# Per-tile spreading of the closing residual, layer norm and output store over the routed-expert block loop, with the pipeline one group longer

A Trainium2 kernel in raw Bass, reviewed for correctness before it was run.

## The reference

~~~python
import numpy as np
import jax
import jax.numpy as jnp
def _softmax(x, axis=-1):
    return jax.nn.softmax(x, axis=axis)
def _gelu(x):
    return jax.nn.gelu(x, approximate=True)
def _silu(x):
    return jax.nn.silu(x)
def _sigmoid(x):
    return jax.nn.sigmoid(x)
def _layernorm(x, axis=-1, eps=1e-05):
    m = jnp.mean(x, axis=axis, keepdims=True)
    v = jnp.var(x, axis=axis, keepdims=True)
    return (x - m) / jnp.sqrt(v + eps)
def _scatter_add(tgt, idx, src, axis=0):
    return tgt.at[idx].add(src)
def _segment_sum(src, seg, n):
    return jax.ops.segment_sum(src, seg, n)
kernel_name = 'mk_seq_postln_d1_jaxref_r8_88af9b'
def setup_inputs(seed: int=0):
    np.random.seed(seed)
    _w = jnp.asarray
    def _L0_attn_setup():
        import jax, jax.numpy as jnp
        import numpy as np
        N_HEADS = 16
        MODEL_DIM = 128
        INPUT_DIM = 128
        HEAD_DIM = MODEL_DIM // N_HEADS
        key = jax.random.key(seed)
        k_x, k_wq, k_bq, k_wo, k_bo = jax.random.split(key, 5)
        B, S = (2, 256)
        x = jax.random.normal(k_x, (B, S, INPUT_DIM), dtype=jnp.float32)
        lim1 = 1.0 / np.sqrt(INPUT_DIM)
        w_qkv = jax.random.uniform(k_wq, (INPUT_DIM, 3 * MODEL_DIM), minval=-lim1, maxval=lim1, dtype=jnp.float32)
        b_qkv = jax.random.uniform(k_bq, (3 * MODEL_DIM,), minval=-lim1, maxval=lim1, dtype=jnp.float32)
        lim2 = 1.0 / np.sqrt(MODEL_DIM)
        w_out = jax.random.uniform(k_wo, (MODEL_DIM, MODEL_DIM), minval=-lim2, maxval=lim2, dtype=jnp.float32)
        b_out = jax.random.uniform(k_bo, (MODEL_DIM,), minval=-lim2, maxval=lim2, dtype=jnp.float32)
        return {'x': x, 'w_qkv': w_qkv, 'b_qkv': b_qkv, 'w_out': w_out, 'b_out': b_out}
    _L0_attn_in = _L0_attn_setup()
    def _L0_ffn_setup():
        import jax, jax.numpy as jnp
        import numpy as np
        D_MODEL, FF_DIM = (128, 256)
        N_SHARED, N_ROUTED, TOP_K = (1, 8, 2)
        BATCH, SEQ = (2, 256)
        key = jax.random.key(seed)
        ks = jax.random.split(key, 8)
        init = lambda k, shape: jax.random.normal(k, shape, jnp.float32) * 0.02
        x = jax.random.normal(ks[0], (BATCH, SEQ, D_MODEL), jnp.float32)
        Wg = init(ks[1], (D_MODEL, N_ROUTED))
        Ws1 = init(ks[2], (D_MODEL, FF_DIM))
        Ws3 = init(ks[3], (D_MODEL, FF_DIM))
        Ws2 = init(ks[4], (FF_DIM, D_MODEL))
        We1 = init(ks[5], (N_ROUTED, D_MODEL, FF_DIM))
        We3 = init(ks[6], (N_ROUTED, D_MODEL, FF_DIM))
        We2 = init(ks[7], (N_ROUTED, FF_DIM, D_MODEL))
        return {'x': x, 'Wg': Wg, 'Ws1': Ws1, 'Ws3': Ws3, 'Ws2': Ws2, 'We1': We1, 'We3': We3, 'We2': We2}
    _L0_ffn_in = _L0_ffn_setup()
    _d = {'L0_attn_x': _L0_attn_in['x'], 'L0_attn_w_qkv': _L0_attn_in['w_qkv'], 'L0_attn_b_qkv': _L0_attn_in['b_qkv'], 'L0_attn_w_out': _L0_attn_in['w_out'], 'L0_attn_b_out': _L0_attn_in['b_out'], 'L0_ffn_Wg': _L0_ffn_in['Wg'], 'L0_ffn_Ws1': _L0_ffn_in['Ws1'], 'L0_ffn_Ws3': _L0_ffn_in['Ws3'], 'L0_ffn_Ws2': _L0_ffn_in['Ws2'], 'L0_ffn_We1': _L0_ffn_in['We1'], 'L0_ffn_We3': _L0_ffn_in['We3'], 'L0_ffn_We2': _L0_ffn_in['We2']}
    _x0 = _d['L0_attn_x']
    _d['L0_attn_x'] = jax.random.normal(jax.random.fold_in(jax.random.key(seed), 1), (8, 512, 128), dtype=_x0.dtype)
    del _x0
    return _d
def reference(L0_attn_x, L0_attn_w_qkv, L0_attn_b_qkv, L0_attn_w_out, L0_attn_b_out, L0_ffn_Wg, L0_ffn_Ws1, L0_ffn_Ws3, L0_ffn_Ws2, L0_ffn_We1, L0_ffn_We3, L0_ffn_We2):
    def _L0_attn_ref(x, w_qkv, b_qkv, w_out, b_out):
        import jax, jax.numpy as jnp
        import numpy as np
        N_HEADS = 16
        MODEL_DIM = 128
        INPUT_DIM = 128
        HEAD_DIM = MODEL_DIM // N_HEADS
        B, S, _ = x.shape
        qkv = x @ w_qkv + b_qkv
        qkv = qkv.reshape(B, N_HEADS, S, 3 * HEAD_DIM)
        q, k, v = jnp.split(qkv, 3, axis=-1)
        scale = 1.0 / np.sqrt(HEAD_DIM).astype(np.float32)
        scores = jnp.einsum('bhqd,bhkd->bhqk', q, k) * scale
        attn = jax.nn.softmax(scores, axis=-1)
        vals = jnp.einsum('bhqk,bhkd->bhqd', attn, v)
        vals = vals.transpose(0, 2, 1, 3).reshape(B, S, N_HEADS * HEAD_DIM)
        return vals @ w_out + b_out
    def _L0_ffn_ref(x, Wg, Ws1, Ws3, Ws2, We1, We3, We2):
        import jax, jax.numpy as jnp
        import numpy as np
        D_MODEL, FF_DIM = (128, 256)
        N_SHARED, N_ROUTED, TOP_K = (1, 8, 2)
        BATCH, SEQ = (2, 256)
        B, S, d = x.shape
        E = Wg.shape[1]
        xf = x.reshape(-1, d)
        T = xf.shape[0]
        gates = jax.nn.sigmoid(xf @ Wg)
        vals, idx = jax.lax.top_k(gates, TOP_K)
        vals = vals / vals.sum(axis=-1, keepdims=True)
        w = jnp.zeros((T, E), x.dtype).at[jnp.arange(T)[:, None], idx].add(vals)
        shared = jax.nn.silu(xf @ Ws1) * (xf @ Ws3) @ Ws2
        h = jax.nn.silu(jnp.einsum('td,edf->tef', xf, We1)) * jnp.einsum('td,edf->tef', xf, We3)
        routed = jnp.einsum('tef,efd,te->td', h, We2, w)
        out = (shared + routed) / (N_SHARED + TOP_K)
        return out.reshape(B, S, d)
    x = L0_attn_x
    x = _layernorm(x + _L0_attn_ref(x, L0_attn_w_qkv, L0_attn_b_qkv, L0_attn_w_out, L0_attn_b_out), axis=-1)
    x = _layernorm(x + _L0_ffn_ref(x, L0_ffn_Wg, L0_ffn_Ws1, L0_ffn_Ws3, L0_ffn_Ws2, L0_ffn_We1, L0_ffn_We3, L0_ffn_We2), axis=-1)
    return x
_drawn_inputs = setup_inputs
def setup_inputs(seed=0):
    import zlib
    import numpy as np
    out = dict(_drawn_inputs(seed))
    spreads = {}
    factors = {'L0_attn_w_qkv': 3.569,
     'L0_attn_b_qkv': 6.055,
     'L0_attn_w_out': 3.353,
     'L0_ffn_Wg': 8.0,
     'L0_ffn_Ws1': 8.0,
     'L0_ffn_Ws3': 8.0,
     'L0_ffn_Ws2': 8.0,
     'L0_ffn_We1': 8.0,
     'L0_ffn_We3': 8.0,
     'L0_ffn_We2': 8.0}
    for name, (base, spread) in spreads.items():
        noise = np.random.default_rng([zlib.crc32(name.encode()), seed]).standard_normal(out[name].shape)
        drawn = base * np.exp(spread * noise) if base else spread * noise
        out[name] = jnp.asarray(drawn.astype(out[name].dtype))
    for name, factor in factors.items():
        out[name] = (out[name] * factor).astype(out[name].dtype)
    return out
~~~

## The kernel before

This version passed the check below.

Parts that the change does not touch are left out, as marked.

~~~python
from contextlib import ExitStack
import concourse.bass as bass
from concourse import mybir
F32 = mybir.dt.float32
F32R = mybir.dt.float32r
BF16 = mybir.dt.bfloat16
I32 = mybir.dt.int32
ALU = mybir.AluOpType
ACT = mybir.ActivationFunctionType
AX = mybir.AxisListType
P = 128
EPS = 1e-5
TOP_K = 2
class Jobs:
    def __init__(self, batches):
        self.quads = 4 * batches
        self.batches = batches
        self.index = {}
        n = 0
        for s in range(-4, self.quads + 4):
            for at in range(8):
                for kind in self.at(s // 4, s % 4, at):
# ... lines 23 to 53 left out
def layer(nc, x, w_qkv, b_qkv, w_out, b_out, wg, ws1, ws3, ws2, we1, we3, we2, out):
    B, S, D = x.shape
    E, _, F = we1.shape
    NC = 16
    HD = D // NC
    NCH = S // P
    QUADS = B * S // P
    TILES = QUADS
    SCALE = 1.0 / float(HD) ** 0.5
    KR = 9 * HD
    PR = 3 * HD
    K_ROWS = [(0, 0, 3), (PR, 1, 3), (PR + 2 * HD, 0, 1), (2 * PR, 2, 3), (2 * PR + HD, 0, 2)]
    STACK_DMAS = 3 + len(K_ROWS)
    KM = KR + 2
    NE = E + 1
    SLOTS = TILES * TOP_K + E
    ROW = D + 2
    NFC = F // P
    NBUF = 8
    assert SLOTS % NBUF == 0 and SLOTS % 8 == 0
    jobs = Jobs(B)
    SETUP_STEPS = 4
    CLEARS = 7
    ALONE = (mybir.EngineType.Pool, mybir.EngineType.SP)
    ctx = ExitStack()
    with ctx:
        def sb(name, shape, dt=F32):
            return ctx.enter_context(nc.sbuf_tensor(name, shape, dt))
        def psum(name, shape):
            return ctx.enter_context(nc.psum_tensor(name, shape, F32))
        def sem(name):
            return ctx.enter_context(nc.semaphore(name))
        parts_dram = nc.dram_tensor("parts_dram", (2, 2, 4, 3, P, 32), BF16).ap()
        x1_dram = nc.dram_tensor("x1_dram", (TILES * P, D), F32).ap()
        slots_dram = nc.dram_tensor("slots_dram", (SLOTS * P, ROW), F32).ap()
        y2_dram = nc.dram_tensor("y2_dram", (1 + TILES * P * TOP_K, D), F32).ap()
# ... lines 90 to 209 left out
        CLEARED = 16 * (SLOTS // 8)
        CONSTS = 11
        high_done = sem("high_done")
        low_done = sem("low_done")
        SPLITS = [(QUADS - 2, at) for at in (1, 3, 5, 7)] + [(QUADS - 1, at) for at in (1, 3, 5, 6, 7)]
        ROUTE_STEPS = 44
        CHOSEN = 14
        PLACED = 38
        def need(eng, s, value):
            if isinstance(value, int) and value <= 0:
                return
            eng.wait_ge(s, value)
            if not isinstance(value, int) and eng.engine in ALONE:
                eng.sem_inc(passed, 1)
# ... lines 224 to 227 left out
        def routing(b):
            return not isinstance(b, int) or 2 <= b <= B
        def run_stages(eng, stage):
            for s in range(-4, 8):
                stage(s // 4, s % 4)
# ... lines 233 to 237 left out
        def choose(dve, b, at):
# ... lines 239 to 243 left out
            if at == 0:
                dve.tensor_scalar(tmp[:], ge[:], 1.0, None, ALU.add).then_inc(route_step, 1)
                done(1)
                dve.reciprocal(g[:], tmp[:]).then_inc(route_step, 1)
# ... lines 248 to 258 left out
            elif at == 3:
                done(6)
                dve.tensor_tensor(hot[:, 0], experts, per_tile(pick[:]), ALU.is_equal).then_inc(route_step, 1)
                done(7)
                dve.scalar_tensor_tensor(g2[:], hot[:, 0], -2.0, g[:], ALU.mult, ALU.add).then_inc(route_step, 1)
            elif at == 4:
                done(8)
# ... lines 266 to 274 left out
            elif at == 6:
                done(12)
                dve.tensor_tensor(hot[:, 1], experts, per_tile(pick[:]), ALU.is_equal).then_inc(route_step, 1)
                done(13)
                dve.tensor_tensor(both[:], hot[:, 0], hot[:, 1], ALU.add).then_inc(route_step, 1)
            else:
                dve.tensor_tensor(tot[:], top[:, 0, :], top[:, 1, :], ALU.add).then_inc(route_step, 1)
                done(15)
                dve.reciprocal(tot[:], tot[:]).then_inc(route_step, 1)
                done(16)
                need(dve, scattered, CLEARED + 16 * NCH * TOP_K * b)
                dve.scalar_tensor_tensor(rows[:, :, :, D + 1].rearrange("p t j -> p j t"), top[:],
                                         1.0 / (1 + TOP_K), tot[:, None, :].broadcast_to([P, TOP_K, NCH]),
                                         ALU.mult, ALU.mult).then_inc(route_step, 1)
        def read_counts(dve, b, bank, read):
            dve.wait_ge(route_step, ROUTE_STEPS * b + 17)
# ... lines 291 to 300 left out
        def place(dve, b, at):
# ... lines 302 to 307 left out
            if at == 0:
# ... lines 309 to 312 left out
                dve.tensor_tensor(fits[:], per_expert(room[:]), limits[:, None, :].broadcast_to([P, E, NCH]),
                                  ALU.add).then_inc(route_step, 1)
                done(19)
                dve.tensor_tensor(held2[:], held[:], cum[:, :, NCH - 1], ALU.add).then_inc(route_step, 1)
                done(21)
                dve.tensor_tensor(fits[:], per_expert(held2[:]), fits[:], ALU.is_gt).then_inc(route_step, 1)
                done(22)
                dve.tensor_reduce(more[:], fits[:], AX.X, ALU.add).then_inc(route_step, 1)
                dve.tensor_tensor(cum[:], cum[:], count[:], ALU.subtract).then_inc(route_step, 1)
            elif at == 1:
# ... lines 323 to 325 left out
                done(24)
                dve.tensor_tensor(cum[:], cum[:], per_expert(held[:]), ALU.add).then_inc(route_step, 1)
                done(25)
                dve.tensor_scalar(ends[:], ends[:], end[:, 0:1], None, ALU.add).then_inc(route_step, 1)
                done(26)
                dve.tensor_tensor(pos[:], before[:], cum[:].rearrange("p e t -> p t e"), ALU.add) \
                   .then_inc(route_step, 1)
            elif at == 2:
# ... lines 334 to 340 left out
                done(30)
                dve.tensor_tensor(pos[:], pos[:], by_tile(shift[:]), ALU.add).then_inc(route_step, 1)
                done(31)
                dve.tensor_tensor(shift2[:], shift2[:], shift[:], ALU.subtract).then_inc(route_step, 1)
            elif at == 3:
                done(33)
                dve.tensor_tensor(tmp[:], tmp[:], by_tile(shift2[:]), ALU.mult).then_inc(route_step, 1)
                done(34)
                dve.tensor_tensor(pos[:], pos[:], tmp[:], ALU.add).then_inc(route_step, 1)
                done(35)
                dve.tensor_tensor(sel[:], hot[:], pos[:, None].broadcast_to([P, TOP_K, NCH, E]), ALU.mult) \
                   .then_inc(route_step, 1)
                done(36)
                dve.tensor_reduce(slot[:], sel[:], AX.X, ALU.add).then_inc(route_step, 1)
                done(37)
                dve.tensor_copy(slot_i[:], slot[:]).then_inc(route_step, 1)
            else:
                dve.scalar_tensor_tensor(shift2[:], more[:], 0.0, shift2[:], ALU.is_gt, ALU.mult) \
                   .then_inc(route_step, 1)
                done(39)
                dve.tensor_tensor(shift[:], shift[:], shift2[:], ALU.add).then_inc(route_step, 1)
                dve.scalar_tensor_tensor(room[:], more[:], float(P), room[:], ALU.mult, ALU.add) \
                   .then_inc(route_step, 1)
                dve.tensor_copy(held[:], held2[:]).then_inc(route_step, 1)
                dve.tensor_copy(end[:], ends[:, E - 1:E]).then_inc(route_step, 1)
                dve.tensor_copy(all_ends[:, bass.ds(b, 1), :], ends[:, None, :]).then_inc(route_step, 1)
                done(ROUTE_STEPS)
        def copy_rows(pool, b):
# ... lines 369 to 374 left out
            need(pool, rows_done, 3 * (b + 1))
            pool.tensor_scalar(ids_i[:], ids_i[:], NCH * P * TOP_K, None, ALU.add).then_inc(ids_done, 1)
        def scatter_rows(pool, b, tiles):
            need(pool, route_step, ROUTE_STEPS * b + PLACED)
            for t in tiles:
                for j in range(TOP_K):
                    pool.indirect_dma_start(slots_dram, bass.IndirectOffsetOnAxis(ap=slot_i[:, j, t:t + 1], axis=0),
                                            rows[:, t, j, :], None).then_inc(scattered, 16)
        def count_rows(pe, bank):
            both_flat = both[:].rearrange("p t e -> p (t e)")
            pe.matmul(bank[:, 0:NCH * E], lower[:], both_flat, start=True, stop=True)
            return pe.matmul(bank[:, NCH * E:2 * NCH * E], ones[:], both_flat, start=True, stop=True)
        def pe_job(pe, kind, b, i):
# ... lines 388 to 429 left out
            elif kind == "gate":
                for c in range(NCH):
                    ins = pe.matmul(shared[:, c * E:(c + 1) * E], x1T[:, c * P:(c + 1) * P], w_g[:],
                                    start=True, stop=True)
            ins.then_inc(job_ready, 1)
        def act_job(act, kind, b, i):
            q = 4 * b + i
# ... lines 437 to 439 left out
            elif kind == "qkv":
# ... lines 441 to 447 left out
                if has(b, i, 1):
                    need(act, v_ready, q + 1)
                    last = act.activation(v_raw[:].rearrange("p h c d -> p (h c d)"), shared[:, 2 * P:3 * P],
                                          ACT.Copy)
                last.then_inc(job_read, 1)
            elif kind == "oT":
                act.activation(valsT[:], shared[:], ACT.Copy).then_inc(job_read, 1)
            elif kind == "x1T":
                act.activation(x1T[:], shared[:], ACT.Copy).then_inc(job_read, 1)
            elif kind == "gate":
                need(act, route_step, ROUTE_STEPS * (b - 2) + 1)
                act.activation(ge[:].rearrange("p t e -> p (t e)"), shared[:, 0:NCH * E], ACT.Exp,
                               scale=-1.0).then_inc(job_read, 1)
        def dve_job(dve, kind, b, i):
            q = 4 * b + i
# ... lines 463 to 474 left out
            elif kind == "mT":
                need(dve, m_loaded, 32 * (q + 1))
                dve.tensor_scalar(m2[:, 0, :], shared[0:16, 0:P], -1.0, None, ALU.mult).then_inc(msplit_step, 1)
                need(dve, msplit_step, q + 2)
                dve.scalar_tensor_tensor(m2[:, 1, :], shared[0:16, 0:P], -1.0, m2[:, 0, :], ALU.mult,
# ... lines 480 to 485 left out
        def statistics(dve, b, at):
            if at == 1:
                dve.wait_ge(job_read, jobs.number("proj", b, 2) + 1)
            if at in (1, 3):
                for c in range(at - 1, at + 1):
                    dve.bn_stats(stats[:, c, :], res[:, c, :]).then_inc(stats_done, 1)
            if at == 5:
                dve.wait_ge(stats_done, NCH * b)
                dve.sem_inc(passed, 1)
                for c in range(NCH):
                    dve.bn_aggr(mv[:, c, :], stats[:, c, :]).then_inc(mv_done, 1)
        def normalize(dve, b, at):
            if at == 1:
# ... lines 499 to 501 left out
            if at in (1, 3):
# ... lines 503 to 505 left out
                if at == 3:
                    ins.then_inc(x1_done, 1)
        def deviation(pool, b):
            need(pool, mv_done, NCH * b)
            pool.tensor_scalar(veps[:], mv[:, :, 1], EPS, None, ALU.add).then_inc(veps_done, 1)
            need(pool, veps_done, b)
            pool.tensor_tensor(rstd[:], veps[:], half[:], ALU.pow).then_inc(rstd_done, 1)
# ... lines 513 to 525 left out
        def load_x1(sp, n):
            sp.dma_start(xsum[:, n].rearrange("p c d -> p (c d)"), x1_rows[n]).then_inc(x1_loaded[n], 16)
        xT_ready = sem("xT_ready")
        xT_high_done = sem("xT_high_done")
# ... lines 530 to 532 left out
        def turn_x(pe, b):
            pe.wait_ge(x1_loaded[b], 16)
            need(pe, xT_low_done, b)
            for c in range(NCH):
                ins = pe.transpose(xT_bank[:, c * P:(c + 1) * P], xsum[:, b, c, :], ident[:])
            ins.then_inc(xT_ready, 1)
        def x_high(act, b):
            act.wait_ge(xT_ready, b + 1)
# ... lines 541 to 546 left out
        def attention_sync(sp):
            sp.dma_start(w_raw[:], w_qkv.rearrange("i (c k d) -> i c k d", k=3, d=HD)).then_inc(qkv_loaded, 16)
            def load_x(b, i):
                if has(b, i, 2):
                    bb, ii = (b, i - 2) if i > 1 else (b - 1, i + 2)
                    need(sp, job_ready, jobs.number("xT", bb, ii) + 1)
                sp.dma_start(xin[:, i % 2, :], x_rows[bass.ds((4 * b + i + 4) * P, P), :]).then_inc(x_loaded[i % 2], 16)
            load_x(-1, 0)
            load_x(-1, 1)
# ... lines 556 to 615 left out
        def attention_gpsimd(pool):
# ... lines 617 to 627 left out
            def clear_slots(n):
                pool.wait_ge(blank_done, 2)
                pool.dma_start(slots_dram[n * 8 * P:(n + 1) * 8 * P, :].rearrange("(p r) d -> p r d", p=P),
                               blank[:, None, :].broadcast_to([P, 8, ROW])).then_inc(scattered, 16)
            def stage(b, i):
                q = 4 * b + i
# ... lines 634 to 650 left out
                if has(b, i, 1):
# ... lines 652 to 654 left out
                    pool.tensor_tensor(v[:, (i + 1) % 2, :, :, 0:HD], v_raw[:],
                                       bv[:, None].broadcast_to([P, 4, NCH, HD]), ALU.add).then_inc(v_ready, 1)
                if routing(b) and i == 0:
                    copy_rows(pool, b - 2)
# ... lines 659 to 670 left out
            def routing_constants():
# ... lines 672 to 681 left out
                pool.tensor_copy(iota_e[:], iota_i[:]).then_inc(const_done, 1)
                pool.tensor_scalar(limits[:], iota_i[:, 0:NCH], float(P), None, ALU.mult).then_inc(const_done, 1)
                pool.memset(after_tile0[:, :, 0:1], 0.0).then_inc(const_done, 1)
            run_stages(pool, stage)
        def attention_scalar(act):
            act.wait_ge(qkv_loaded, 16)
            act.activation(wk[:].rearrange("p (d c) -> p c d", d=HD), w_raw[:, :, 1, :], ACT.Copy).then_inc(wk_done, 1)
            def stage(b, i):
# ... lines 690 to 696 left out
                for j in range(4):
                    for u in range(2):
                        for c in range(2):
                            if has(b, i, 0):
# ... lines 701 to 703 left out
                                act.activation(prob[:, i % 2, j, 2 * u + c, :], scoreB[:, c], ACT.Exp,
                                               scale=SCALE).then_inc(exp_done, 1)
                        for kind in jobs.at(b, i, 2 * j + u):
                            if kind not in ("valsT", "proj", "mT", "counts"):
# ... lines 708 to 766 left out
        def attention_tensor(pe):
            pe.wait_ge(setup, 2)
            def stage(b, i):
# ... lines 770 to 772 left out
                def score_a(at, c):
                    if has(b, i, 2):
# ... lines 775 to 779 left out
                        if c == 1:
                            ins.then_inc(a_ready, 1)
                def score_b(at, c):
                    if has(b, i, 0):
# ... lines 784 to 787 left out
                        pe.matmul(scoreB[:, c], ks[0:KM, i, j, kc * P:(kc + 1) * P], qs[0:KM, i, j, :],
                                  start=True, stop=True).then_inc(b_ready, 1)
                for at in range(8):
                    j, u = at // 2, at % 2
# ... lines 792 to 799 left out
                    if u == 1 and has(b, i, -1):
# ... lines 801 to 807 left out
                        if j == 3:
                            ins.then_inc(pv_done, 1)
            run_stages(pe, stage)
        late = prob[:, 1].rearrange("p h c t -> p (h c t)")
# ... lines 812 to 846 left out
        BESIDE = {0: ("counts", "valsT"), 1: ("oT",), 2: ("proj",), 7: ("x1T",), 8: ("gate",)}
        COUNT_AT, OWNER_AT = 16, 24
        STAGE_OF = {"counts": 1, "valsT": 1, "oT": 1, "proj": 2, "x1T": 3, "gate": 3}
# ... lines 850 to 852 left out
        STEPS = 4 * B
        G = SLOTS // NBUF
# ... lines 855 to 859 left out
        routed = sem("routed")
        block_loaded = [sem(f"block_loaded{n}") for n in range(NBUF)]
        siluT_done = sem("siluT_done")
        gatedT_done = sem("gatedT_done")
# ... lines 864 to 871 left out
        gT_ready = sem("gT_ready")
        gT_copied = sem("gT_copied")
        y_ready = sem("y_ready")
        y_done = sem("y_done")
        y_stored = [sem(f"y_stored{n}") for n in range(NBUF)]
        yb_loaded = [sem(f"yb_loaded{r}") for r in range(2)]
        pair_done = sem("pair_done")
        z_done = sem("z_done")
        fstats_done = sem("fstats_done")
        fmv_done = sem("fmv_done")
        fve_done = sem("fve_done")
        frs_done = sem("frs_done")
        fmr_done = sem("fmr_done")
        norm_done = sem("norm_done")
        out_stored = [sem(f"out_stored{r}") for r in range(2)]
        def last(n):
            return int(isinstance(n, int) and n == B - 1)
        def run_blocks(eng, block):
            def group(k):
                for r in range(NBUF):
                    block(k, r)
            for k in range(3):
                group(k)
            with eng.Fori(3, G - 1) as k:
                group(k)
            for k in range(G - 1, G + 2):
                group(k)
        def ends_batch(k, back):
            return not isinstance(k, int) or 0 <= k - back < B
        def exists(k, r, back=0):
            return not isinstance(k, int) or 0 <= NBUF * k + r - back < SLOTS
        hT = scoreA[:].rearrange("p a b x -> p (a b) x")
        ys_bank = scoreB[:, 1]
        def moe_gpsimd(pool):
            pool.wait_ge(pv_done, QUADS)
            pool.iota(block_no_i[:], pattern=[[0, 1]], base=0, channel_multiplier=1).then_inc(late_const, 1)
            pool.memset(turn[:], 1.0).then_inc(late_const, 1)
            pool.wait_ge(late_const, 2)
            pool.tensor_copy(block_no[:], block_no_i[:]).then_inc(late_const, 1)
            pool.memset(turn[:, :, E - 1:E], float(1 - E)).then_inc(late_const, 1)
            deviation(pool, B)
            scatter_rows(pool, B - 2, range(NCH))
            copy_rows(pool, B - 1)
            scatter_rows(pool, B - 1, range(NCH))
            def final_deviation(n):
                need(pool, fmv_done, 4 * n + 4)
                need(pool, norm_done, n)
                pool.tensor_scalar(fve[:], fmv[:, :, 1], EPS, None, ALU.add).then_inc(fve_done, 1)
                pool.tensor_scalar(fneg[:], fmv[:, :, 0], -1.0, None, ALU.mult).then_inc(fve_done, 1)
                need(pool, fve_done, 2 * (n + 1))
                pool.tensor_tensor(frs[:], fve[:], half[:], ALU.pow).then_inc(frs_done, 1)
                need(pool, frs_done, n + 1)
                pool.tensor_tensor(fmr[:], fneg[:], frs[:], ALU.mult).then_inc(fmr_done, 1)
            def block(k, r):
                n = NBUF * k + r
                if r == 0 and ends_batch(k, 3):
                    final_deviation(k - 3)
                if not exists(k, r):
                    return
                need(pool, block_loaded[r], 16 * (k + 1))
                need(pool, y_done, n + 1)
                pool.indirect_dma_start(y2_dram, bass.IndirectOffsetOnAxis(ap=eb[:, r, D:D + 1].bitcast(I32), axis=0),
                                        yo[:, r, :], None, bounds_check=TOP_K * TILES * P, oob_is_err=False) \
                    .then_inc(y_stored[r], 16)
            run_blocks(pool, block)
        def moe_sync(sp):
            store_x1(sp, B)
            sp.wait_ge(x1_stored, 64 * B)
            load_x1(sp, B - 1)
            sp.wait_ge(scattered, CLEARED + 16 * TILES * TOP_K)
            def load_pairs(n):
                if not last(n):
                    need(sp, pair_done, n)
                sp.dma_start(yb[:, last(n)].rearrange("p c j d -> p (c j d)"),
                             y2_rows[n] if isinstance(n, int) else y2_rows[bass.ds(n, 1)].rearrange("b p x -> (b p) x")) \
                  .then_inc(yb_loaded[last(n)], 16)
            def store_out(n):
                need(sp, norm_done, n + 1)
                sp.dma_start(out_rows[n] if isinstance(n, int) else out_rows[bass.ds(n, 1)].rearrange("b p x -> (b p) x"),
                             z[:, last(n)].rearrange("p c d -> p (c d)")).then_inc(out_stored[last(n)], 16)
            def block(k, r):
                n = NBUF * k + r
                if exists(k, r) or k == G:
                    need(sp, y_stored[r], 16 * k)
                if exists(k, r):
                    sp.dma_start(eb[:, r, :], slots_dram[bass.ds(n * P, P), :]).then_inc(block_loaded[r], 16)
                if r == NBUF - 1 and ends_batch(k, 2):
                    load_pairs(k - 2)
                if r == NBUF - 1 and ends_batch(k, 3):
                    store_out(k - 3)
            run_blocks(sp, block)
            sp.wait_ge(out_stored[0], 16 * (B - 1))
            sp.wait_ge(out_stored[1], 16)
        def moe_vector(dve):
            def beside(n):
                if n == 0:
                    read_counts_job(dve, B)
                    dve_job(dve, "valsT", B, 1)
                elif n in (1, 2):
                    place(dve, B - 2, n - 1)
                elif n == 3:
                    dve_job(dve, "proj", B, 2)
                    statistics(dve, B, 1)
                elif n == 4:
                    statistics(dve, B, 3)
                    statistics(dve, B, 5)
                elif n == 5:
                    place(dve, B - 2, 2)
                elif n == 6:
                    normalize(dve, B, 1)
                    normalize(dve, B, 3)
# ... lines 983 to 995 left out
                elif n == OWNER_AT - 1:
                    dve.wait_ge(late_const, 4)
                    dve.scalar_tensor_tensor(passed_ends[:], all_ends[:], block_no[:, 0:1], turn[:], ALU.is_le,
                                             ALU.mult).then_inc(owner_done, 1)
                    dve.wait_ge(owner_done, 1)
                    dve.tensor_reduce(owner[:], passed_ends[:].rearrange("p b e -> p (b e)"), AX.X, ALU.add) \
                       .then_inc(owner_done, 1)
                elif n == OWNER_AT + 1:
                    dve.wait_ge(owner_ready, 1)
                    dve.tensor_copy(owner_i[0:1, :], late_owner).then_inc(routed, 1)
            def add_shared(b):
                dve.wait_ge(ys_ready, b + 1)
                dve.scalar_tensor_tensor(xsum[:, b], ys_bank.rearrange("p (c d) -> p c d", d=D), 1.0 / (1 + TOP_K),
                                         xsum[:, b], ALU.mult, ALU.add).then_inc(sum_done, 1)
            for n in range(STEPS):
                b, c = n // 4, n % 4
                if c == 0 and b >= 2:
                    add_shared(b - 2)
                if c % 2:
                    need(dve, ys_ready, b - 1)
                    dve.wait_ge(siluT_done, 2 * b + c // 2 + 1)
                    dve.wait_ge(hT_ready, n + 1)
                    dve.tensor_tensor(gatedT_shared[:, b % 2, c // 2, :], hT[:, c], silu_shared[:, c // 2, :],
                                      ALU.mult).then_inc(gatedT_done, 1)
                if c == 2 and b + 1 < B:
                    x_low(dve, b + 1)
                beside(n)
            def ebT_lows(r, n):
                need(dve, ebT_high_done, n + 1)
                need(dve, h_ready, n - 1)
                dve.tensor_tensor(ebT_low[:, r % 2, 0:P], scoreA[:, 1, r % 2, 0:P],
                                  ebT_high[:, r % 2, 0:P].bitcast(F32), ALU.subtract).then_inc(ebT_low_done, 1)
            add_shared(B - 2)
            add_shared(B - 1)
            ebT_lows(0, 0)
            ebT_lows(1, 1)
            def add_pair(n):
                to = z[:, last(n)]
                if last(n):
                    dve.wait_ge(yb_loaded[1], 16)
                else:
                    need(dve, yb_loaded[0], 16 * (n + 1))
                    need(dve, out_stored[0], 16 * n)
                pairs = yb[:, last(n)]
                dve.tensor_tensor(to, pairs[:, :, 0, :], pairs[:, :, 1, :], ALU.add).then_inc(pair_done, 1)
                dve.wait_ge(pair_done, n + 1)
                dve.tensor_tensor(to, to, xsum[:, n] if isinstance(n, int) else
                                  xsum[:, bass.ds(n, 1)].rearrange("p b c d -> p (b c) d"), ALU.add).then_inc(z_done, 1)
            def final_statistics(n):
                dve.wait_ge(z_done, n + 1)
                for c in range(4):
                    dve.bn_stats(fst[:, c, :], z[:, last(n), c, :]).then_inc(fstats_done, 1)
            def final_mean(n):
                dve.wait_ge(fstats_done, 4 * n + 4)
                need(dve, fmr_done, n)
                dve.sem_inc(passed, 1)
                for c in range(4):
                    dve.bn_aggr(fmv[:, c, :], fst[:, c, :]).then_inc(fmv_done, 1)
            dve.wait_ge(sum_done, B)
            def block(k, r):
                n = NBUF * k + r
                if r == 0 and ends_batch(k, 3):
                    final_mean(k - 3)
                if r == NBUF - 2 and ends_batch(k, 2):
                    add_pair(k - 2)
                if r == NBUF - 1 and ends_batch(k, 2):
                    final_statistics(k - 2)
                if exists(k, r):
                    dve.wait_ge(silu_done, n + 1)
                    need(dve, gT_ready, n - 1)
                    dve.tensor_tensor(gated[:, r % 2, :], scoreA[:, 0, r % 2, F:2 * F], silu[:, r % 2, :], ALU.mult) \
                       .then_inc(gated_done, 1)
                if exists(k, r, 1):
                    dve.wait_ge(gT_ready, n)
                    need(dve, y_ready, n - 2)
                    dve.tensor_copy(gatedT[:, (r - 1) % 2, :], pvp[:, 0:F]).then_inc(gT_copied, 1)
                if exists(k, r, -2):
                    ebT_lows(r + 2, n + 2)
            run_blocks(dve, block)
        def moe_scalar(act):
            for n in range(STEPS):
                b, c = n // 4, n % 4
                if c % 2 == 0:
                    act.wait_ge(hT_ready, n + 1)
                    need(act, gatedT_done, 2 * (b - 1) + c // 2 + 1)
                    act.activation(silu_shared[:, c // 2, :], hT[:, c], ACT.Silu).then_inc(siluT_done, 1)
                if c == 1 and b + 1 < B:
                    x_high(act, b + 1)
                for kind in BESIDE.get(n, ()):
                    if kind in ("oT", "x1T", "gate"):
                        act_job(act, kind, B, STAGE_OF[kind])
            def ebT_highs(r, n):
                act.wait_ge(ebT_ready, n + 1)
                need(act, h_ready, n - 1)
                act.activation(ebT_high[:, r % 2, 0:P], scoreA[:, 1, r % 2, 0:P], ACT.Copy).then_inc(ebT_high_done, 1)
            ebT_highs(0, 0)
            ebT_highs(1, 1)
            def final_normalize(n):
                need(act, fmr_done, n + 1)
                for c in range(4):
                    at = z[:, last(n), c, :]
                    ins = act.activation(at, at, ACT.Identity, scale=frs[:, c:c + 1], bias=fmr[:, c:c + 1])
                ins.then_inc(norm_done, 1)
            def block(k, r):
                n = NBUF * k + r
                if r == NBUF // 2 and ends_batch(k, 3):
                    final_normalize(k - 3)
                if exists(k, r):
                    act.wait_ge(h_ready, n + 1)
                    need(act, gated_done, n - 1)
                    act.activation(silu[:, r % 2, :], scoreA[:, 0, r % 2, 0:F], ACT.Silu).then_inc(silu_done, 1)
                if exists(k, r, 2):
                    c = (r - 2) % NBUF
                    act.wait_ge(y_ready, n - 1)
                    need(act, y_stored[c], 16 * (k if r >= 2 else k - 1))
                    act.activation(yo[:, c, :], scoreB[:, r % 2, 0:D], ACT.Copy,
                                   scale=eb[:, c, D + 1:D + 2]).then_inc(y_done, 1)
                if exists(k, r, -2):
                    ebT_highs(r + 2, n + 2)
            run_blocks(act, block)
        def moe_tensor(pe):
            registers = [pe.alloc_register(f"expert{n}") for n in range(4)]
            def load_expert(k, r):
                if exists(k, r):
                    pe.reg_load(registers[r % 4], owner_i[0:1, bass.ds(NBUF * k + r, 1)])
            def expert(r):
                return pe.snap(registers[r % 4], min_val=0, max_val=E - 1)
            w13_parts = [w[:].rearrange("p e k f -> p (e k f)") for w in (w13_high, w13_low)]
            w2_flat = w2[:].rearrange("p e c d -> p (e c d)")
            def beside(n):
                for kind in BESIDE.get(n, ()):
                    pe_job(pe, kind, B, STAGE_OF[kind])
                if n == COUNT_AT:
                    pe.wait_ge(job_read, jobs.total)
                    pe.wait_ge(route_step, ROUTE_STEPS * (B - 1) + CHOSEN)
                    count_rows(pe, shared).then_inc(counts_ready, 1)
                if n == OWNER_AT:
                    pe.wait_ge(counts_read, 1)
                    pe.wait_ge(owner_done, 2)
                    pe.transpose(late_owner, owner[:, 0:1], ident[:]).then_inc(owner_ready, 1)
            def shared_results(b, tiles):
# ... lines 1137 to 1139 left out
                for t in tiles:
                    for f in range(NFC):
                        ins = pe.matmul(ys_bank[:, t * P:(t + 1) * P],
                                        gatedT_shared[:, b % 2, f, t * P:(t + 1) * P], w2[:, E, f, :],
                                        start=(f == 0), stop=(f == NFC - 1))
                if tiles[-1] == NCH - 1:
                    ins.then_inc(ys_ready, 1)
            pe.wait_ge(low_done, NE)
            for n in range(STEPS):
# ... lines 1149 to 1155 left out
                pe.matmul(hT[:, c], low, ebT_high[:, b % 2, :], start=False, stop=False)
                pe.matmul(hT[:, c], high, ebT_low[:, b % 2, :], start=False, stop=True).then_inc(hT_ready, 1)
                if c == 0 and b + 1 < B:
                    turn_x(pe, b + 1)
# ... lines 1160 to 1162 left out
            def turn_block(k, r, n):
                pe.wait_ge(block_loaded[r % NBUF], 16 * (k + r // NBUF + 1))
                pe.transpose(scoreA[:, 1, r % 2, 0:P], eb[:, r % NBUF, 0:D], ident[:]).then_inc(ebT_ready, 1)
            shared_results(B - 1, range(NCH))
            pe.wait_ge(routed, 1)
# ... lines 1168 to 1170 left out
            def block(k, r):
                n = NBUF * k + r
                if exists(k, r):
                    e = expert(r)
                    pe.wait_ge(ebT_low_done, n + 1)
                    high, low = (w[:, bass.ds(e * 2 * F, 2 * F)] for w in w13_parts)
                    h = scoreA[:, 0, r % 2, :]
                    pe.matmul(h, ebT_high[:, r % 2, 0:P], high, start=True, stop=False)
                    pe.matmul(h, ebT_high[:, r % 2, 0:P], low, start=False, stop=False)
                    pe.matmul(h, ebT_low[:, r % 2, 0:P], high, start=False, stop=True).then_inc(h_ready, 1)
                    load_expert(k, r + 1)
                if exists(k, r, 1):
                    pe.wait_ge(gated_done, n)
                    need(pe, gT_copied, n - 1)
                    for c in range(NFC):
                        ins = pe.transpose(pvp[:, c * P:(c + 1) * P], gated[:, (r - 1) % 2, c * P:(c + 1) * P],
                                           ident[:])
                    ins.then_inc(gT_ready, 1)
                if exists(k, r, 2):
                    e = expert(r - 2)
                    if not exists(k, r, 1):
                        pe.wait_ge(gT_copied, n - 1)
                    if not exists(k, r):
                        pe.wait_ge(y_done, n - 3)
                    y = scoreB[:, r % 2, 0:D]
                    for c in range(NFC):
                        ins = pe.matmul(y, gatedT[:, r % 2, c * P:(c + 1) * P],
                                        w2_flat[:, bass.ds(e * NFC * D + c * D, D)],
                                        start=(c == 0), stop=(c == NFC - 1))
                    ins.then_inc(y_ready, 1)
                if exists(k, r, -2):
                    turn_block(k, r + 2, n + 2)
            run_blocks(pe, block)
        with nc.Block() as program:
            @program.sync
            def _(sp):
                attention_sync(sp)
                moe_sync(sp)
            @program.gpsimd
            def _(pool):
                attention_gpsimd(pool)
                moe_gpsimd(pool)
            @program.scalar
            def _(act):
                attention_scalar(act)
                moe_scalar(act)
            @program.vector
            def _(dve):
                attention_vector(dve)
                moe_vector(dve)
            @program.tensor
            def _(pe):
                attention_tensor(pe)
                moe_tensor(pe)
_INS = ["L0_attn_x", "L0_attn_w_qkv", "L0_attn_b_qkv", "L0_attn_w_out", "L0_attn_b_out", "L0_ffn_Wg", "L0_ffn_Ws1",
        "L0_ffn_Ws3", "L0_ffn_Ws2", "L0_ffn_We1", "L0_ffn_We3", "L0_ffn_We2"]
def kernel(**inputs):
    import numpy as np
    import concourse.bacc as bacc
    from concourse.bass_utils import run_bass_kernel_spmd
    nc = bacc.Bacc("TRN2", target_bir_lowering=False, num_devices=1)
    arrays, args = {}, []
    for name in _INS:
        a = np.ascontiguousarray(inputs[name])
        arrays[f"in_{name}"] = a
        args.append(nc.dram_tensor(f"in_{name}", a.shape, mybir.dt.from_np(a.dtype), kind="ExternalInput").ap())
    out = nc.dram_tensor("out", inputs["L0_attn_x"].shape, F32, kind="ExternalOutput").ap()
# ... lines 1238 to 1241 left out
~~~

## The change

The closing work of each batch on VectorE (sum of the two expert rows, residual add, statistics) ran as whole-batch bursts around the end of a group of eight blocks. The change cuts it into four tile-sized pieces and places one small piece after each block's own work, so the expert pipeline is not held up by a long burst. The epsilon add and the negation of the mean move from GpSimd to VectorE, normalization is spread over several ScalarE blocks, and the output store moves to the ScalarE queue. Prologue and epilogue of the block loop grow to cover the later stage, and the program block is opened with `no_gpsimd_drain=True`.

~~~diff
--- before.py
+++ after.py
@@ -889,13 +889,13 @@
         def run_blocks(eng, block):
             def group(k):
                 for r in range(NBUF):
                     block(k, r)
-            for k in range(3):
+            for k in range(4):
                 group(k)
-            with eng.Fori(3, G - 1) as k:
+            with eng.Fori(4, G - 1) as k:
                 group(k)
-            for k in range(G - 1, G + 2):
+            for k in range(G - 1, G + 4):
                 group(k)
         def ends_batch(k, back):
             return not isinstance(k, int) or 0 <= k - back < B
         def exists(k, r, back=0):
@@ -913,20 +913,17 @@
             scatter_rows(pool, B - 2, range(NCH))
             copy_rows(pool, B - 1)
             scatter_rows(pool, B - 1, range(NCH))
             def final_deviation(n):
-                need(pool, fmv_done, 4 * n + 4)
-                need(pool, norm_done, n)
-                pool.tensor_scalar(fve[:], fmv[:, :, 1], EPS, None, ALU.add).then_inc(fve_done, 1)
-                pool.tensor_scalar(fneg[:], fmv[:, :, 0], -1.0, None, ALU.mult).then_inc(fve_done, 1)
                 need(pool, fve_done, 2 * (n + 1))
+                need(pool, norm_done, 4 * n)
                 pool.tensor_tensor(frs[:], fve[:], half[:], ALU.pow).then_inc(frs_done, 1)
                 need(pool, frs_done, n + 1)
                 pool.tensor_tensor(fmr[:], fneg[:], frs[:], ALU.mult).then_inc(fmr_done, 1)
             def block(k, r):
                 n = NBUF * k + r
-                if r == 0 and ends_batch(k, 3):
-                    final_deviation(k - 3)
+                if r == 0 and ends_batch(k, 4):
+                    final_deviation(k - 4)
                 if not exists(k, r):
                     return
                 need(pool, block_loaded[r], 16 * (k + 1))
                 need(pool, y_done, n + 1)
@@ -940,26 +937,20 @@
             load_x1(sp, B - 1)
             sp.wait_ge(scattered, CLEARED + 16 * TILES * TOP_K)
             def load_pairs(n):
                 if not last(n):
-                    need(sp, pair_done, n)
+                    need(sp, pair_done, 4 * n)
                 sp.dma_start(yb[:, last(n)].rearrange("p c j d -> p (c j d)"),
                              y2_rows[n] if isinstance(n, int) else y2_rows[bass.ds(n, 1)].rearrange("b p x -> (b p) x")) \
                   .then_inc(yb_loaded[last(n)], 16)
-            def store_out(n):
-                need(sp, norm_done, n + 1)
-                sp.dma_start(out_rows[n] if isinstance(n, int) else out_rows[bass.ds(n, 1)].rearrange("b p x -> (b p) x"),
-                             z[:, last(n)].rearrange("p c d -> p (c d)")).then_inc(out_stored[last(n)], 16)
             def block(k, r):
                 n = NBUF * k + r
                 if exists(k, r) or k == G:
                     need(sp, y_stored[r], 16 * k)
                 if exists(k, r):
                     sp.dma_start(eb[:, r, :], slots_dram[bass.ds(n * P, P), :]).then_inc(block_loaded[r], 16)
                 if r == NBUF - 1 and ends_batch(k, 2):
                     load_pairs(k - 2)
-                if r == NBUF - 1 and ends_batch(k, 3):
-                    store_out(k - 3)
             run_blocks(sp, block)
             sp.wait_ge(out_stored[0], 16 * (B - 1))
             sp.wait_ge(out_stored[1], 16)
         def moe_vector(dve):
@@ -1028,39 +1019,55 @@
             add_shared(B - 2)
             add_shared(B - 1)
             ebT_lows(0, 0)
             ebT_lows(1, 1)
-            def add_pair(n):
-                to = z[:, last(n)]
-                if last(n):
+            def add_pair(n, c):
+                if c == 0 and last(n):
                     dve.wait_ge(yb_loaded[1], 16)
-                else:
+                elif c == 0:
                     need(dve, yb_loaded[0], 16 * (n + 1))
                     need(dve, out_stored[0], 16 * n)
                 pairs = yb[:, last(n)]
-                dve.tensor_tensor(to, pairs[:, :, 0, :], pairs[:, :, 1, :], ALU.add).then_inc(pair_done, 1)
-                dve.wait_ge(pair_done, n + 1)
-                dve.tensor_tensor(to, to, xsum[:, n] if isinstance(n, int) else
-                                  xsum[:, bass.ds(n, 1)].rearrange("p b c d -> p (b c) d"), ALU.add).then_inc(z_done, 1)
-            def final_statistics(n):
-                dve.wait_ge(z_done, n + 1)
-                for c in range(4):
-                    dve.bn_stats(fst[:, c, :], z[:, last(n), c, :]).then_inc(fstats_done, 1)
-            def final_mean(n):
-                dve.wait_ge(fstats_done, 4 * n + 4)
-                need(dve, fmr_done, n)
+                dve.tensor_tensor(z[:, last(n), c], pairs[:, c, 0, :], pairs[:, c, 1, :], ALU.add).then_inc(pair_done, 1)
+            def add_sum(n, c):
+                to = z[:, last(n), c]
+                dve.wait_ge(pair_done, 4 * n + c + 1)
+                dve.tensor_tensor(to, to, xsum[:, n, c] if isinstance(n, int) else
+                                  xsum[:, bass.ds(n, 1), c].rearrange("p b d -> p (b d)"), ALU.add).then_inc(z_done, 1)
+            def final_statistics(n, c):
+                dve.wait_ge(z_done, 4 * n + c + 1)
                 dve.sem_inc(passed, 1)
-                for c in range(4):
-                    dve.bn_aggr(fmv[:, c, :], fst[:, c, :]).then_inc(fmv_done, 1)
+                dve.bn_stats(fst[:, c, :], z[:, last(n), c, :]).then_inc(fstats_done, 1)
+            def final_mean(n, c):
+                dve.wait_ge(fstats_done, 4 * n + c + 1)
+                if c == 0:
+                    need(dve, fve_done, 2 * n)
+                dve.sem_inc(passed, 1)
+                dve.bn_aggr(fmv[:, c, :], fst[:, c, :]).then_inc(fmv_done, 1)
+                if c == 3:
+                    dve.wait_ge(fmv_done, 4 * n + 4)
+                    need(dve, fmr_done, n)
+                    dve.tensor_scalar(fve[:], fmv[:, :, 1], EPS, None, ALU.add).then_inc(fve_done, 1)
+                    dve.tensor_scalar(fneg[:], fmv[:, :, 0], -1.0, None, ALU.mult).then_inc(fve_done, 1)
+            def beside_block(k, r):
+                c = r // 2
+                early = isinstance(k, int) and k >= G
+                if r == 0 and ends_batch(k, 4):
+                    final_statistics(k - 4, 3)
+                if r == (0 if early else 1) and ends_batch(k, 4):
+                    final_mean(k - 4, 3)
+                if ends_batch(k, 3):
+                    if r % 2 == 0:
+                        if c:
+                            final_statistics(k - 3, c - 1)
+                        add_pair(k - 3, c)
+                    else:
+                        if c:
+                            final_mean(k - 3, c - 1)
+                        add_sum(k - 3, c)
             dve.wait_ge(sum_done, B)
             def block(k, r):
                 n = NBUF * k + r
-                if r == 0 and ends_batch(k, 3):
-                    final_mean(k - 3)
-                if r == NBUF - 2 and ends_batch(k, 2):
-                    add_pair(k - 2)
-                if r == NBUF - 1 and ends_batch(k, 2):
-                    final_statistics(k - 2)
                 if exists(k, r):
                     dve.wait_ge(silu_done, n + 1)
                     need(dve, gT_ready, n - 1)
                     dve.tensor_tensor(gated[:, r % 2, :], scoreA[:, 0, r % 2, F:2 * F], silu[:, r % 2, :], ALU.mult) \
@@ -1070,8 +1077,9 @@
                     need(dve, y_ready, n - 2)
                     dve.tensor_copy(gatedT[:, (r - 1) % 2, :], pvp[:, 0:F]).then_inc(gT_copied, 1)
                 if exists(k, r, -2):
                     ebT_lows(r + 2, n + 2)
+                beside_block(k, r)
             run_blocks(dve, block)
         def moe_scalar(act):
             for n in range(STEPS):
                 b, c = n // 4, n % 4
@@ -1089,18 +1097,19 @@
                 need(act, h_ready, n - 1)
                 act.activation(ebT_high[:, r % 2, 0:P], scoreA[:, 1, r % 2, 0:P], ACT.Copy).then_inc(ebT_high_done, 1)
             ebT_highs(0, 0)
             ebT_highs(1, 1)
-            def final_normalize(n):
+            def final_normalize(n, c):
                 need(act, fmr_done, n + 1)
-                for c in range(4):
-                    at = z[:, last(n), c, :]
-                    ins = act.activation(at, at, ACT.Identity, scale=frs[:, c:c + 1], bias=fmr[:, c:c + 1])
-                ins.then_inc(norm_done, 1)
+                at = z[:, last(n), c, :]
+                act.activation(at, at, ACT.Identity, scale=frs[:, c:c + 1], bias=fmr[:, c:c + 1]).then_inc(norm_done, 1)
+            def store_out(n):
+                need(act, norm_done, 4 * (n + 1))
+                act.dma_start(out_rows[n] if isinstance(n, int) else out_rows[bass.ds(n, 1)].rearrange("b p x -> (b p) x"),
+                              z[:, last(n)].rearrange("p c d -> p (c d)")).then_inc(out_stored[last(n)], 16)
+            NORMALIZED_AT = {4: (0,), 5: (1,), 6: (2, 3)}
             def block(k, r):
                 n = NBUF * k + r
-                if r == NBUF // 2 and ends_batch(k, 3):
-                    final_normalize(k - 3)
                 if exists(k, r):
                     act.wait_ge(h_ready, n + 1)
                     need(act, gated_done, n - 1)
                     act.activation(silu[:, r % 2, :], scoreA[:, 0, r % 2, 0:F], ACT.Silu).then_inc(silu_done, 1)
@@ -1111,8 +1120,13 @@
                     act.activation(yo[:, c, :], scoreB[:, r % 2, 0:D], ACT.Copy,
                                    scale=eb[:, c, D + 1:D + 2]).then_inc(y_done, 1)
                 if exists(k, r, -2):
                     ebT_highs(r + 2, n + 2)
+                if ends_batch(k, 4):
+                    for c in NORMALIZED_AT.get(r, ()):
+                        final_normalize(k - 4, c)
+                    if r == NBUF - 1:
+                        store_out(k - 4)
             run_blocks(act, block)
         def moe_tensor(pe):
             registers = [pe.alloc_register(f"expert{n}") for n in range(4)]
             def load_expert(k, r):
@@ -1200,9 +1214,9 @@
                     ins.then_inc(y_ready, 1)
                 if exists(k, r, -2):
                     turn_block(k, r + 2, n + 2)
             run_blocks(pe, block)
-        with nc.Block() as program:
+        with nc.Block(no_gpsimd_drain=True) as program:
             @program.sync
             def _(sp):
                 attention_sync(sp)
                 moe_sync(sp)
~~~

## The check

The check is the build for the chip, then a run in the instruction-level simulator with its race detector on. The run must end, and the outputs must be finite and agree with the reference within bounds. The ways it can end:

A. it passes
B. a data race: two accesses to the same memory (SBUF, PSUM or DRAM) that nothing orders, a PSUM bank conflict among them
C. a semaphore race: a wait that different increments can meet, or an increment or clear that is not ordered with a wait and can change what the wait sees
D. deadlock or hang: instructions wait on each other for ever, whether the build finds the cycle, the simulator stops, or the run times out
E. NaN or inf turns up in an output or on the way
F. wrong values: finite, but they differ from the reference by more than the check allows
G. a read of memory that was never written or still holds another tile's data, or an access out of bounds
H. the build refuses the kernel: no space, an operand or instruction that the hardware rules do not allow, or a check of the builder such as low-precision accumulation
I. the chip stops the program with an error

## The review, before the run

Sizes: B = 8, SLOTS = 72, NBUF = 8, G = 9. The loop is now k = 0..3 static, 4..7 in `Fori`, 8..12 static. `ends_batch(k, 4)` covers k = 4..11, so k = 12 does nothing. In the dynamic part, batches k-2, k-3 and k-4 are all valid and never the last.

**1. `yb` reuse: SP against VectorE.** `last(n)` is 0 for batches 0..6, so they share `yb[:, 0]`. SP calls `load_pairs(k - 2)` at r = 7 and first waits with `need(sp, pair_done, 4 * n)`. The adds moved from k = n+2 to k = n+3: `add_pair(k - 3, c)` at r = 0, 2, 4, 6. The load kept its place.

Take k = 3:
- SP at (3,7) has loaded `eb[:, 7]`. It then runs `load_pairs(1)` and waits for `pair_done` >= 4. The fourth increment is `add_pair(0, 3)` in VectorE's `beside_block(3, 6)`.
- In VectorE's block (3,6), `ebT_lows(r + 2, n + 2)` is `ebT_lows(8, 32)` and stands before `beside_block(k, r)`. It waits for `ebT_high_done` >= 33.
- ScalarE's `ebT_highs(8, 32)` waits for `ebT_ready` >= 33.
- TensorE's `turn_block(3, 8, 32)` waits for `block_loaded[0]` >= 16*(3+1+1) = 80.
- SP adds 16 to that semaphore once per k at r = 0, so 80 needs the load at (4,0). That load comes after the blocked `load_pairs(1)` in SP's stream.

The cycle is SP → VectorE → ScalarE → TensorE → SP. Nothing else increments `pair_done`. In the old code `add_pair(n - 1)` ran at group k-1, r = 6, a whole group before the load that waits for it.

**2. `z` reuse: VectorE against ScalarE.** `z[:, 0]` is also single for batches 0..6. At (4,0), `add_pair(1, 0)` waits for `need(dve, out_stored[0], 16 * n)`, that is 16. The only source is `store_out(0)`, which ScalarE now issues at (4,7). To get there ScalarE needs `h_ready` = 40, hence `ebT_low_done` = 40. VectorE stopped at (4,0) has supplied only blocks up to 34, a count of 35. This is a second, independent cycle that would bite even if the first were moved. The wait itself is necessary: batch 0's tile 0 in `z[:, 0]` is normalized only at ScalarE block (4,4). Before, SP issued the store and could run ahead of VectorE.

**3. Semaphore counts.**
- `norm_done` is 4 per batch; the waits use `4 * n` and `4 * (n + 1)`. Consistent.
- `z_done`, `pair_done`, `fstats_done` and `fmv_done` are 4 per batch with waits of 4n+c+1 or 4n+4, and of 4n for `pair_done` in `load_pairs`. Consistent.
- `fve_done` is 2 per batch. GpSimd waits 2(n+1); VectorE waits 2n before overwriting `fmv`. Consistent.
- `out_stored[0]` totals 7*16 and `out_stored[1]` 16, which matches SP's closing waits.

**4. Data ordering before the stop.** `add_sum` waits on `pair_done`, `bn_stats` on `z_done`, and `bn_aggr` on `fstats_done`. The first batch reuses no buffer. `yb_loaded[0]` >= 16 is met by SP at (2,7), where `need` returns at once because 4n is 0. No race shows before (3,6). VectorE passes (3,5), since the block (3,7) load is issued ahead of the blocked wait.

**5. `fve`, `fneg`, `frs`, `fmr`.** Overwriting `fve` and `fneg` waits on `fmr_done` >= n. Overwriting `frs` and `fmr` waits on all four normalizations of the previous batch. Safe.

**6. Build.** The slices `z[:, last(n), c]` and `xsum[:, bass.ds(n, 1), c].rearrange("p b d -> p (b d)")` both give [128, 128]. A plain DMA issued from ScalarE is legal, as the Trainium skill's "DMA: Bandwidth & Descriptors" page states. `no_gpsimd_drain=True` is the only new builder argument and a small unknown.

**7. Numerics.** The arithmetic and its order are unchanged per element; only the engine of two operations moves.

Least trust: the wait on `pair_done` in `load_pairs`, read together with the new position of `add_pair`; next, the wait on `out_stored[0]`.

Chances: A 2%, B 1%, C 2%, D 92%, E 0.5%, F 0.5%, G 0.5%, H 1%, I 0.5%.

Forecast: D.

## The result

The version deadlocked.

~~~text
DeadlockException: Deadlock detected!
simulate(): machine quiescent with 7 timeline(s) still parked — deadlock:
  core 0 I-1395: parked on SemWait { wait: SyncWait { sync_type: semaphore, id: 183, ant_name: Some("y_done"), wait_mode: sem_ge_imm, wait_value: Some(30), wait_reg: None }, receive_overhead_ns: 8 }
  core 0 I-2894: parked on SemWait { wait: SyncWait { sync_type: semaphore, id: 174, ant_name: Some("ebT_ready"), wait_mode: sem_ge_imm, wait_value: Some(33), wait_reg: None }, receive_overhead_ns: 4 }
  core 0 I-4658: parked on SemWait { wait: SyncWait { sync_type: semaphore, id: 175, ant_name: Some("ebT_high_done"), wait_mode: sem_ge_imm, wait_value: Some(33), wait_reg: None }, receive_overhead_ns: 11 }
  core 0 I-545: parked on SemWait { wait: SyncWait { sync_type: semaphore, id: 194, ant_name: Some("pair_done"), wait_mode: sem_ge_imm, wait_value: Some(4), wait_reg: None }, receive_overhead_ns: 0 }
  core 0 I-8707: parked on DeviceAcquire { device: Engine { engine: PE, component: WAIT_STAGE }, role: OTHER, parts: DeviceParts { mask: 65535, mode: 0 } }
  core 0 I-8707: parked on SemWait { wait: SyncWait { sync_type: semaphore, id: 162, ant_name: Some("block_loaded0"), wait_mode: sem_ge_imm, wait_value: Some(80), wait_reg: None }, receive_overhead_ns: 29 }
  core 0 I-8709: parked on DeviceAcquire { device: Engine { engine: PE, component: WAIT_STAGE }, role: OTHER, parts: DeviceParts { mask: 65535, mode: 0 } }
  Core 0: ACT waits for PE, PE waits for SP, SP waits for DVE, DVE waits for ACT.
  The program has branches, so an instruction said to be still to come may never run.
  Core 0: ACT is stuck at I-2894 (EventSemaphore, just before kernel.py:1098): ebT_ready (Sem174) is 32 and must be >= 33. PE I-8707 (Matmult, kernel.py:1179) would add 1, but PE is stuck at it; 15 more instructions would add to it.
  Core 0: PE is stuck at I-8707 (Matmult, kernel.py:1179): block_loaded0 (Sem162) is 64 and must be >= 80. SP I-563 (DMACopy, kernel.py:950) would add 16, but comes 6 instructions after I-545, where SP is stuck; 1 more instruction would add to it.
  Core 0: SP is stuck at I-545 (DMACopy, kernel.py:942): pair_done (Sem194) is 3 and must be >= 4. DVE I-4663 (TensorTensor, kernel.py:1030) would add 1, but comes 4 instructions after I-4658, where DVE is stuck; 16 more instructions would add to it.
  Core 0: DVE is stuck at I-4658 (EventSemaphore, just before kernel.py:1017): ebT_high_done (Sem175) is 32 and must be >= 33. ACT I-2895 (Activation, kernel.py:1098) would add 1, but comes 1 instruction after I-2894, where ACT is stuck; 15 more instructions would add to it.
[cut]
~~~

## Why

The fault is that the reader of `yb` moved one group later while the loader stayed where it was. SP still calls `load_pairs(k - 2)` at r = 7. VectorE now calls `add_pair(k - 3, c)` at r = 0, 2, 4, 6, where the old code called `add_pair(k - 2)` at r = 6. Batches 0 to 6 share `yb[:, 0]`, so loading batch 1 must wait for all four adds of batch 0: `need(sp, pair_done, 4 * n)` with n = 1 is 4.

The four streams around group k = 3, in code order:

- SP, block (3,7): load `eb[:, 7]`, then `load_pairs(1)` (waiter, `pair_done` >= 4). The load of `eb[:, 0]` at (4,0) comes after it.
- VectorE, block (3,6): `ebT_lows(8, 32)` (waiter, `ebT_high_done` >= 33). `beside_block(3, 6)`, with `add_pair(0, 3)`, comes after it.
- ScalarE, block (3,6): `ebT_highs(8, 32)` waits for `ebT_ready` >= 33.
- TensorE, block (3,6): `turn_block(3, 8, 32)` waits for `block_loaded[0]` >= 16*(3+1+1) = 80.

So SP waits for VectorE, VectorE for ScalarE, ScalarE for TensorE, and TensorE for SP's load at (4,0). The tool prints that ring. `pair_done` is 3, from r = 0, 2 and 4 of group 3. `block_loaded0` is 64, four loads for k = 0 to 3. The tool's "16 more instructions would add to it" also fits: four adds in the loop body and four each for k = 8, 9 and 10. So I-4663 is the last add before the loop, `add_pair(0, 3)`. GpSimd's wait for `y_done` >= 30 is a bystander: ScalarE makes that increment at (3,7), one block past where it stands.

Before the change, `add_pair(0)` stood at (2,6), a group ahead of the `load_pairs(1)` that waits for it.

By reading, a second ring lies behind the first; it was not run. At (4,0), `add_pair(1, 0)` waits for `out_stored[0]` >= 16, which only `store_out(0)` supplies. That store needs `norm_done` 4, hence `fmr_done` 1, hence `fve_done` 2. VectorE itself raises `fve_done` in `final_mean(0, 3)` at (4,1), after the wait. One `z[:, 0]` cannot serve batch n until its store at (n+4,7) and batch n+1 from (n+4,0).

No repair is shown. Moving `beside_block(k, r)` above the `ebT_lows(r + 2, n + 2)` lines would open the printed ring, since everything VectorE needs up to that point of (3,6) is issued ahead of SP's blocked load. It would leave the `z` ring.

A repair that by reading covers both, not run, is to use the two slots of `yb` and `z` by batch parity instead of by `last(n)`, provided the second slots, whose allocation is not printed, are free that early. Every wait on `yb_loaded` and `out_stored`, SP's closing waits included, is then counted per slot. `load_pairs(n)` waits for `pair_done` >= 4*(n-1), and `add_pair(n, 0)` waits for the store of batch n-2. The loop body would have to hold two groups so that the parity is static. The wait in `load_pairs` then looks back a full group, as before; the wait in `add_pair` at (n+3,0) looks back to ScalarE's store at (n+2,7), which stands ahead of the `ebT_highs` that VectorE needs in (n+3,0).

Deleting either wait would not be a cure: the load would overwrite pairs still to be added, or the add would overwrite tiles still to be normalized or stored.

The move of the epsilon add and the negation to VectorE, the longer epilogue and the ScalarE store queue are not in the printed ring. Neither is `no_gpsimd_drain=True`, whose effect nothing printed shows. The factor 4 is in the ring as the matching count for four adds per batch, and the longer prologue as the place where group 3 now stands; neither makes the ring. What the version would compute past group 3 is not settled.

## On a chip

The kernel would hang on a chip too: the waits of the ring are semaphore waits in four engine streams, and nothing outside the ring increments them. This rests on the code and on the Trainium skill's "Debugging Trainium Hangs", which lists an unsatisfiable set of semaphore waits as a cause of a kernel hang.

## The review in hindsight

The review was right, in letter and in mechanism. The deciding step was to write out what stands before the fourth add in VectorE's own block: "`ebT_lows(8, 32)` and stands before `beside_block(k, r)`". From there it followed the waits through ScalarE and TensorE back to a load behind SP's blocked one. Its values of 4, 33, 33 and 80 are the ones the tool prints.

The second ring holds as the review wrote it. It reaches `store_out(0)` through `h_ready` = 40; its remark "Before, SP issued the store and could run ahead of VectorE" is true of the old code but does not point to a cure. A shorter proof sits in `beside_block`: for k = 4, `add_pair(k - 3, 0)` stands at r = 0 and `final_mean(k - 4, 3)` at r = 1. VectorE therefore waits for a result that needs its own later instruction, and giving the store back to SP would not help.

## What to carry to other kernels

When a consumer is moved to a later stage of a software pipeline, look again at every wait for its buffer to be free: a producer left in place may now block ahead of the very load that lets the consumer arrive. For each such wait, write down the trip and position of the waiter and of the increment it needs, then list what stands before that increment on its own engine. When a stage is stretched over a whole group, count the buffer's life from first write to last read; if it reaches past the next batch's first write, and that last read needs work that stands behind this write on the writer's own engine, one slot no longer serves.
